# A change to a kernel

A Trainium2 kernel in raw Bass. Each change is traced through the code before it is run; then its result is given, and at the end why.

## The inputs

From the reference program:

~~~python
kernel_name = 'mk_xattn_seq_d1_seqx_r4_48f312'
~~~

The reference program's inputs, by name, type and shape:

~~~text
x: float32 [32, 256, 256]
ctx_1024: float32 [32, 77, 256]
mask_BxSxS2_bk0: bool [32, 256, 77]
L0_xattn_qn_w: float32 [256]
L0_xattn_qn_b: float32 [256]
L0_xattn_cn_w: float32 [256]
L0_xattn_cn_b: float32 [256]
L0_xattn_n2_w: float32 [256]
L0_xattn_n2_b: float32 [256]
L0_xattn_q_w: float32 [256, 256]
L0_xattn_kv_w: float32 [256, 512]
L0_xattn_proj_w: float32 [256, 256]
L0_xattn_proj_b: float32 [256]
L0_xattn_fc1_w: float32 [256, 1024]
L0_xattn_fc1_b: float32 [1024]
L0_xattn_fc2_w: float32 [1024, 256]
L0_xattn_fc2_b: float32 [256]
~~~

## The kernel

This version passes the check below. Parts that the changes do not touch are left out, as marked.

~~~python
import concourse.bass as bass
from concourse import mybir
from contextlib import ExitStack
def xattn_block(nc, x, ctx, mask, qn_w, qn_b, cn_w, cn_b, n2_w, n2_b, q_w, kv_w, proj_w, proj_b,
                fc1_w, fc1_b, fc2_w, fc2_b, out):
    F32 = mybir.dt.float32
    F32R = mybir.dt.float32r
    BF16 = mybir.dt.bfloat16
    ALU = mybir.AluOpType
    ACT = mybir.ActivationFunctionType
    X = mybir.AxisListType.X
    B, N, C = x.shape
    M = ctx.shape[1]
    HID = fc1_w.shape[1]
    H, D = 16, 16
    P = 128
    EPS = 1e-5
    SCALE = float(D) ** -0.5
    MASKED = -float(2 ** 127)
    NB = 2
    PAIRS = B // NB
    TT = NB * N // P
    KC = C // P
    HC = HID // P
    G = H * D // P
    HG = H // G
    UNITS = TT * G
    BG = NB * G
    MP = -(-M // D) * D
    NM = HG * MP // P
    HM = HG // 2 * M
    TN = TT * P
    HALF = P // 2
    K_STEPS = G + 4 + 2
    es = ExitStack()
    with es:
        def sb(name, shape, dt=F32):
            return es.enter_context(nc.sbuf_tensor(name, shape, dt))
        def sem(name):
            return es.enter_context(nc.semaphore(name))
        qw_hi, qw_lo = sb("qw_hi", [P, KC, C], F32R), sb("qw_lo", [P, KC, C], F32R)
        kvw_hi, kvw_lo = sb("kvw_hi", [P, KC, 2 * C], F32R), sb("kvw_lo", [P, KC, 2 * C], F32R)
        pw_hi, pw_lo = sb("pw_hi", [P, KC, C], F32R), sb("pw_lo", [P, KC, C], F32R)
        w1_hi, w1_lo = sb("w1_hi", [P, KC, HID], F32R), sb("w1_lo", [P, KC, HID], F32R)
        w2_hi, w2_lo = sb("w2_hi", [P, HC, C], F32R), sb("w2_lo", [P, HC, C], F32R)
        vec_rows = sb("vec_rows", [6 * KC + HC, P])
        vecs = sb("vecs", [P, 6, KC])
        fc1b = sb("fc1b", [P, HC])
        bias = sb("bias", [P, 2 * G + HC])
        bv = sb("bv", [M, C])
        projb = sb("projb", [P, C])
        fc2b = sb("fc2b", [P, C])
        ident = sb("ident", [P, P])
        ident_bf = sb("ident_bf", [P, P], BF16)
        head_of = sb("head_of", [P, HG])
        head_of4 = sb("head_of4", [P, HG // 2])
        chunk_head = sb("chunk_head", [P, NM, HG])
        neg_half = sb("neg_half", [P, TT + NB])
        eps = sb("eps", [P, TT + NB])
        NP = 4
        probs = [sb(f"probs{u}", [P, HG, MP]) for u in range(NP)]
        flat = [p[:].rearrange("p h m -> p (h m)") for p in probs]
        probsT = [sb(f"probsT{k}", [P, NM, N]) for k in range(2)]
        g_f = [sb(f"g_f{k}", [P, TN]) for k in range(2)]
        xin = [sb(f"xin{k}", [P, TT, C]) for k in range(2)]
        x1 = [sb(f"x1_{k}", [P, TT, C]) for k in range(2)]
        ctxin = sb("ctxin", [M, NB, C])
        xn = sb("xn", [P, TT, C])
        cn = sb("cn", [M, NB, C])
        stats = sb("stats", [P, TT + NB, 6])
        moms = sb("moms", [P, TT + NB, 2])
        rstd = sb("rstd", [P, TT + NB])
        stats2 = sb("stats2", [P, TT, 6])
        moms2 = sb("moms2", [P, TT, 2])
        rstd2 = sb("rstd2", [P, TT])
        hn = xn
        xT_hi, xT_lo = sb("xT_hi", [P, KC, TN], F32R), sb("xT_lo", [P, KC, TN], F32R)
        hT_hi, hT_lo = sb("hT_hi", [P, KC, TN], F32R), sb("hT_lo", [P, KC, TN], F32R)
        cT_hi, cT_lo = sb("cT_hi", [P, KC, NB * M], F32R), sb("cT_lo", [P, KC, NB * M], F32R)
        q_st = sb("q_st", [P, G, 2, TN], F32R)
        k_st = sb("k_st", [P, 2, G, NB, M])
        k_lo = sb("k_lo", [P, G, NB, M])
        kd_st = sb("kd_st", [P, BG, 2, HM], F32R)
        kd_lo = sb("kd_lo", [P, BG, HM], F32R)
        v_rows = sb("v_rows", [MP, NB * C])
        v_rep = sb("v_rep", [P, BG, NM, D])
        vd = sb("vd", [P, BG, NM, HG * D])
        mask_u8 = sb("mask_u8", [P, TT, M], mask.dtype)
        mask_b = [sb(f"mask_b{k}", [P, TT, M], BF16) for k in range(2)]
        rmax = [sb(f"rmax{k}", [P, HG]) for k in range(2)]
        carrier = sb("carrier", [P, 1])
        rsum = sb("rsum", [P, HG])
        rinv = [sb(f"rinv{k}", [P, HG]) for k in range(NP)]
        oT_hi, oT_lo = sb("oT_hi", [P, G, TN], F32R), sb("oT_lo", [P, G, TN], F32R)
        with ExitStack() as first_user:
            def raw(name, k, n):
                return first_user.enter_context(nc.sbuf_tensor(name, [P, k, n], F32))
            raw_w1, raw_w2 = raw("raw_w1", KC, HID), raw("raw_w2", HC, C)
            raw_q, raw_kv, raw_p = raw("raw_q", KC, C), raw("raw_kv", KC, 2 * C), raw("raw_p", KC, C)
        g_hi, g_lo = sb("g_hi", [P, HC, TN], F32R), sb("g_lo", [P, HC, TN], F32R)
        v_dram = nc.dram_tensor("v_dram", [2, NB * H, MP, D], F32, kind="Internal").ap()
        S = es.enter_context(nc.psum_tensor("S", [P, 2, 512], F32))
        T = [es.enter_context(nc.psum_tensor(f"T{k}", [P, 512], F32)) for k in range(2)]
        R = es.enter_context(nc.psum_tensor("R", [P, 512], F32))
        ctx_cols = R[:, 0:KC * NB * M].rearrange("p (k n) -> p k n", k=KC)
        Q = es.enter_context(nc.psum_tensor("Q", [P, 512], F32))
        F = [es.enter_context(nc.psum_tensor(f"F{k}", [P, 512], F32)) for k in range(2)]
        consts = sem("consts")
        qkv_loaded = sem("qkv_loaded")
        pw_loaded = sem("pw_loaded")
        mlp_loaded = sem("mlp_loaded")
        vecs_loaded = sem("vecs_loaded")
        rows_loaded = sem("rows_loaded")
        vecs_mm = sem("vecs_mm")
        vecs_done = sem("vecs_done")
        bias_mm = sem("bias_mm")
        w_hi_done = sem("w_hi_done")
        setup_done = sem("setup_done")
        x_loaded = sem("x_loaded")
        ctx_loaded = sem("ctx_loaded")
        mask_loaded = sem("mask_loaded")
        mask_ready = sem("mask_ready")
        stats_done = sem("stats_done")
        moms_done = sem("moms_done")
        rstd_step = sem("rstd_step")
        xn_done = sem("xn_done")
        cn_done = sem("cn_done")
        xb_done = sem("xb_done")
        cT_mm = sem("cT_mm")
        cT_hi_done = sem("cT_hi_done")
        cT_lo_done = sem("cT_lo_done")
# ... lines 132 to 135 left out
        k_step = sem("k_step")
        kd_done = sem("kd_done")
        v_mm = sem("v_mm")
        v_rows_done = sem("v_rows_done")
# ... lines 140 to 174 left out
        def least(n):
            return max(n, 0) if isinstance(n, int) else n
        def mlp_weight_part(n):
            if n < 4:
                k, cols = n // 2, slice(n % 2 * (HID // 2), (n % 2 + 1) * (HID // 2))
                return w1_hi[:, k, cols], w1_lo[:, k, cols], raw_w1[:, k, cols], k
            k = slice(n % 4 * (HC // 4), (n % 4 + 1) * (HC // 4))
            return w2_hi[:, k], w2_lo[:, k], raw_w2[:, k], None
        def min_pair(j):
            return min(j, PAIRS) if isinstance(j, int) else j
        def pairs_of(eng, body):
            body(0, 0, False, True, True)
            body(1, 1, True, True, True)
            with eng.Fori(0, PAIRS // 2 - 2) as i:
                body(2 * i + 2, 0, True, True, True)
                body(2 * i + 3, 1, True, True, True)
            body(PAIRS - 2, 0, True, True, False)
            body(PAIRS - 1, 1, True, False, False)
        block = es.enter_context(nc.Block())
        @block.sync
        def _(sp):
            def load_x(j, par):
                if not isinstance(j, int):
                    sp.wait_ge(consts, CONSTS)
                sp.wait_ge(x1_done, least(2 * (j - 1)))
                sp.dma_start(xin[par][:], x.rearrange("b (t p) c -> p (b t) c", p=P)[:, bass.ts(j, TT), :]).then_inc(x_loaded, 16)
            def load_ctx(j):
                if not isinstance(j, int):
                    sp.wait_ge(consts, CONSTS)
                sp.wait_ge(cn_done, NB * j)
                sp.dma_start(ctxin[:], ctx.rearrange("b m c -> m b c")[:, bass.ts(j, NB), :]).then_inc(ctx_loaded, 16)
            def load_mask(j):
                if not isinstance(j, int):
                    sp.wait_ge(consts, CONSTS)
                sp.wait_ge(mask_ready, j)
                sp.dma_start(mask_u8[:], mask.rearrange("b (t p) m -> p (b t) m", p=P)[:, bass.ts(j, TT), :]).then_inc(mask_loaded, 16)
            def spread_v(j, par):
                sp.wait_ge(v_rows_done, j + 1)
                sp.dma_start(v_dram[par].rearrange("x m d -> m x d"), v_rows[:].rearrange("m (x d) -> m x d", d=D)).then_inc(v_stored, 16)
                sp.wait_ge(v_stored, 16 * (j + 1))
                sp.wait_ge(vd_done, BG * j)
                sp.dma_start(v_rep[:], v_dram[par].rearrange("(g h) m d -> g (h m) d", h=HG)
                             .rearrange("g (c p) d -> p g c d", p=P)).then_inc(v_gathered, 16)
            def store(j, par, half):
                sp.wait_ge(consts, CONSTS)
                sp.wait_ge(y_done, 2 * j + half + 1)
                dst = out.rearrange("b (t p) c -> p (b t) c", p=P)
                sp.dma_start(dst[:, bass.ds(j * TT + half * 2, 2), :], x1[par][:, 2 * half:2 * half + 2]).then_inc(y_stored, 16)
            load_ctx(0)
            load_x(0, 0)
            for dst, src in ((raw_kv, kv_w), (raw_q, q_w)):
                sp.dma_start(dst[:], src.rearrange("(k p) n -> p k n", p=P)).then_inc(qkv_loaded, 16)
            load_mask(0)
            sp.wait_ge(vecs_loaded, 7 * 16)
            sp.wait_ge(qkv_loaded, 2 * 16)
            sp.dma_start(raw_p[:], proj_w.rearrange("(k p) n -> p k n", p=P)).then_inc(pw_loaded, 16)
            for dst, src in ((raw_w1, fc1_w), (raw_w2, fc2_w)):
                sp.dma_start(dst[:], src.rearrange("(k p) n -> p k n", p=P)).then_inc(mlp_loaded, 16)
            load_ctx(1)
            spread_v(0, 0)
            load_mask(1)
            def body(j, par, mlp, prep, ahead):
                if prep:
                    load_x(j + 1, 1 - par)
                if ahead:
                    load_ctx(j + 2)
                if prep:
                    spread_v(j + 1, 1 - par)
                if ahead:
                    load_mask(j + 2)
                if mlp:
                    store(j - 1, 1 - par, 0)
                    store(j - 1, 1 - par, 1)
            pairs_of(sp, body)
            store(PAIRS - 1, 1, 0)
            store(PAIRS - 1, 1, 1)
            sp.wait_ge(y_stored, 32 * PAIRS)
            sp.wait_ge(v_stored, 16 * PAIRS)
        @block.gpsimd
        def _(pool):
            pool.memset(ident[:], 0.0).then_inc(consts, 1)
            pool.memset(head_of[:], 1.0).then_inc(consts, 1)
            pool.memset(chunk_head[:], 1.0).then_inc(consts, 1)
            pool.memset(neg_half[:], -0.5).then_inc(consts, 1)
            pool.memset(eps[:], EPS).then_inc(consts, 1)
            pool.memset(v_rows[:], 0.0).then_inc(consts, 1)
            pool.memset(moms[:], 1.0).then_inc(consts, 1)
            pool.wait_ge(consts, 7)
            pool.affine_select(out=ident[:], in_=ident[:], compare_op=ALU.not_equal, fill=1.0, base=0,
                               pattern=[[-1, P]], channel_multiplier=1).then_inc(consts, 1)
            pool.affine_select(out=head_of[:], in_=head_of[:], compare_op=ALU.is_ge, fill=0.0, base=0,
                               pattern=[[-D, HG]], channel_multiplier=1).then_inc(consts, 1)
            pool.affine_select(out=chunk_head[:], in_=chunk_head[:], compare_op=ALU.is_ge, fill=0.0, base=0,
                               pattern=[[P, NM], [-MP, HG]], channel_multiplier=1).then_inc(consts, 1)
            pool.wait_ge(consts, 10)
            pool.affine_select(out=head_of[:], in_=head_of[:], compare_op=ALU.is_ge, fill=0.0, base=D - 1,
                               pattern=[[D, HG]], channel_multiplier=-1).then_inc(consts, 1)
            pool.affine_select(out=chunk_head[:], in_=chunk_head[:], compare_op=ALU.is_ge, fill=0.0, base=MP - 1,
                               pattern=[[-P, NM], [MP, HG]], channel_multiplier=-1).then_inc(consts, 1)
            pool.wait_ge(consts, 12)
            pool.tensor_tensor(head_of4[:], head_of[:, 0:HG // 2], head_of[:, HG // 2:], ALU.add).then_inc(consts, 1)
            pool.wait_ge(consts, CONSTS)
            def rstd_x(j):
                pool.wait_ge(xn_done, TT * j)
                pool.wait_ge(cn_done, NB * j)
                pool.wait_ge(moms_done, (TT + NB) * (j + 1))
                pool.tensor_tensor(rstd[:], moms[:, :, 1], eps[:], ALU.add).then_inc(rstd_step, 1)
                pool.wait_ge(rstd_step, 2 * j + 1)
                pool.tensor_tensor(rstd[:], rstd[:], neg_half[:], ALU.pow).then_inc(rstd_step, 1)
            def rstd_h(j):
                pool.wait_ge(hn_done, TT * j)
                pool.wait_ge(moms2_done, TT * (j + 1))
                pool.tensor_tensor(rstd2[:], moms2[:, :, 1], eps[:, 0:TT], ALU.add).then_inc(rstd2_step, 1)
                pool.wait_ge(rstd2_step, 2 * j + 1)
                pool.tensor_tensor(rstd2[:], rstd2[:], neg_half[:, 0:TT], ALU.pow).then_inc(rstd2_step, 1)
            def add_proj_b(j, par):
                pool.wait_ge(xn_done, TT * (j + 1))
                pool.tensor_tensor(xin[par][:], xin[par][:], projb[:].unsqueeze(1).to_broadcast([P, TT, C]),
                                   ALU.add).then_inc(xb_done, 1)
            def add_fc2_b(j, par):
                pool.wait_ge(hn_done, TT * (j + 1))
                pool.tensor_tensor(x1[par][:], x1[par][:], fc2b[:].unsqueeze(1).to_broadcast([P, TT, C]),
                                   ALU.add).then_inc(x1b_done, 1)
            def spread_k(j, bg):
                b, g = divmod(bg, G)
                pool.wait_ge(k_step, K_STEPS * (j + 1))
                pool.wait_ge(s_mm, least(UNITS * (j - 1) + 2 * bg + 2))
                for part, src in ((kd_st[:, bg, 0], k_st[:, 0, g, b]), (kd_st[:, bg, 1], k_st[:, 1, g, b]),
                                  (kd_lo[:, bg], k_lo[:, g, b])):
                    pool.tensor_tensor(part.rearrange("p (h m) -> p h m", m=M),
                                       src.unsqueeze(1).to_broadcast([P, HG // 2, M]),
                                       head_of4[:].unsqueeze(2).to_broadcast([P, HG // 2, M]), ALU.mult).then_inc(kd_done, 1)
            def spread_v(j, bg):
                pool.wait_ge(v_gathered, 16 * (j + 1))
                pool.wait_ge(o_mm, least(BG * (j - 1) + bg + 1))
                pool.tensor_tensor(vd[:, bg].rearrange("p c (h d) -> p c h d", d=D),
                                   v_rep[:, bg].unsqueeze(2).to_broadcast([P, NM, HG, D]),
                                   chunk_head[:].unsqueeze(3).to_broadcast([P, NM, HG, D]),
                                   ALU.mult).then_inc(vd_done, 1)
            def weigh(j, u):
                pool.wait_ge(rinv_done, UNITS * j + u + 1)
                p = probs[u % NP][:, :, 0:M]
                pool.tensor_tensor(p, p, rinv[u % NP][:].unsqueeze(2).to_broadcast([P, HG, M]),
                                   ALU.mult).then_inc(weighed, 1)
            rstd_x(0)
            pool.wait_ge(rows_loaded, 2 * 16)
            add_proj_b(0, 0)
            for bg in range(BG):
                spread_k(0, bg)
            for bg in range(BG):
                spread_v(0, bg)
            weigh(0, 0)
            weigh(0, 1)
            weigh(0, 2)
            def body(j, par, mlp, prep, ahead):
                weigh(j, 3)
                if prep:
                    rstd_x(j + 1)
                weigh(j, 4)
                weigh(j, 5)
                if prep:
                    add_proj_b(j + 1, 1 - par)
                if mlp:
                    add_fc2_b(j - 1, 1 - par)
                weigh(j, 6)
                if prep:
                    spread_k(j + 1, 0)
                    spread_v(j + 1, 0)
                weigh(j, 7)
                if prep:
                    spread_v(j + 1, 1)
                    spread_k(j + 1, 1)
                    spread_v(j + 1, 2)
                    spread_k(j + 1, 2)
                    weigh(j + 1, 0)
                    weigh(j + 1, 1)
                    spread_k(j + 1, 3)
                    spread_v(j + 1, 3)
                    weigh(j + 1, 2)
                rstd_h(j)
# ... lines 355 to 357 left out
        def _(act):
            for k, v in enumerate((qn_w, qn_b, cn_w, cn_b, n2_w, n2_b)):
                act.dma_start(vec_rows[k * KC:(k + 1) * KC], v.rearrange("(k p) -> k p", p=P)).then_inc(vecs_loaded, 16)
            act.dma_start(vec_rows[6 * KC:], fc1_b.rearrange("(k p) -> k p", p=P)).then_inc(vecs_loaded, 16)
            act.dma_start(projb[:], proj_b.unsqueeze(0).to_broadcast([P, C])).then_inc(rows_loaded, 16)
            act.dma_start(fc2b[:], fc2_b.unsqueeze(0).to_broadcast([P, C])).then_inc(rows_loaded, 16)
            act.wait_ge(vecs_done, 2)
            act.wait_ge(qkv_loaded, 2 * 16)
# ... lines 366 to 368 left out
            def proj_weight_high():
                act.wait_ge(pw_loaded, 16)
                act.activation(pw_hi[:], raw_p[:], ACT.Copy).then_inc(w_hi_done, 1)
            def mlp_weight_high(n):
                act.wait_ge(mlp_loaded, 2 * 16)
                hi, _, raw, k = mlp_weight_part(n)
                if n < 4:
                    act.activation(hi, raw, ACT.Copy, scale=vecs[:, 4, k:k + 1]).then_inc(w_hi_done, 1)
                else:
                    act.activation(hi, raw, ACT.Copy).then_inc(w_hi_done, 1)
            def cT_high(j):
                act.wait_ge(cT_mm, j + 1)
                act.wait_ge(k_mm, j)
                act.wait_ge(v_mm, j)
                act.activation(cT_hi[:], ctx_cols, ACT.Copy).then_inc(cT_hi_done, 1)
            def xT_high(j, k):
                act.wait_ge(xT_mm, KC * j + k + 1)
                act.wait_ge(q_mm, G * j)
                act.activation(xT_hi[:, k], R[:], ACT.Copy).then_inc(xT_hi_done, 1)
            def q_high(j, g):
                act.wait_ge(q_mm, G * j + g + 1)
                act.wait_ge(s_mm, least(UNITS * (j - 1) + 6 + 2 * g))
                for a in range(2):
                    rows = slice(a * HALF, (a + 1) * HALF)
                    act.activation(q_st[rows, g, a], Q[rows, :], ACT.Identity, bias=bias[rows, g:g + 1]).then_inc(q_hi_done, 1)
            def exp(j, u):
                act.wait_ge(shifted, UNITS * j + u + 1)
                act.activation(probs[u % NP][:, :, 0:M], probs[u % NP][:, :, 0:M], ACT.Exp, scale=SCALE).then_inc(exp_done, 1)
            def pT_copy(j, bg, s):
                n = 1 if s == 2 else 2
                act.wait_ge(pT_mm, 3 * (BG * j + bg) + s + 1)
                act.wait_ge(o_mm, least(BG * j + bg - 1))
                act.activation(probsT[bg % 2][:, 2 * s:2 * s + n], T[(3 * bg + s) % 2][:, 0:n * N].rearrange("p (c n) -> p c n", n=N),
                               ACT.Copy).then_inc(pT_done, 1)
            def high_o(j, bg):
                b, g = divmod(bg, G)
                act.wait_ge(o_mm, BG * j + bg + 1)
                act.wait_ge(proj_mm, least(2 * (j - 1) + b + 1))
                act.activation(oT_hi[:, g, b * N:(b + 1) * N], Q[:, 0:N], ACT.Copy).then_inc(o_hi_done, 1)
            def hT_high(j, k):
                act.wait_ge(setup_done, ALL_READY)
                act.wait_ge(hT_mm, KC * j + k + 1)
                act.wait_ge(f1_mm, HC * j)
                act.activation(hT_hi[:, k], F[k][:], ACT.Copy).then_inc(hT_hi_done, 1)
            def gelu(j, k):
                act.wait_ge(f1_mm, HC * j + k + 1)
                act.wait_ge(g_lo_done, least(HC * j + max(k - 1, 0)))
                act.wait_ge(f2_mm, 2 * j)
                b1 = bias[:, 2 * G + k:2 * G + k + 1]
                act.activation(g_f[k % 2][:], F[k % 2][:], ACT.Gelu, bias=b1).then_inc(gelu_done, 1)
                act.activation(g_hi[:, k], F[k % 2][:], ACT.Gelu, bias=b1).then_inc(g_hi_done, 1)
# ... lines 420 to 507 left out
            hT_high(PAIRS - 1, 0)
            hT_high(PAIRS - 1, 1)
            for k in range(HC):
                gelu(PAIRS - 1, k)
        @block.vector
        def _(dve):
            def low(dst, src, hi):
                return dve.tensor_tensor(dst, src, hi.bitcast(F32), ALU.subtract)
            def ln_stats(j, par):
                dve.wait_ge(rstd_step, 2 * j)
                dve.wait_ge(x_loaded, 16 * (j + 1))
                for t in range(TT):
                    dve.bn_stats(stats[:, t], xin[par][:, t]).then_inc(stats_done, 1)
                dve.wait_ge(ctx_loaded, 16 * (j + 1))
                for b in range(NB):
                    dve.bn_stats(stats[0:M, TT + b], ctxin[:, b]).then_inc(stats_done, 1)
            def ln_moments(j):
                dve.wait_ge(stats_done, (TT + NB) * (j + 1))
                dve.memset(carrier[:], 0.0)
                for t in range(TT):
                    dve.bn_aggr(moms[:, t], stats[:, t]).then_inc(moms_done, 1)
                for b in range(NB):
                    dve.bn_aggr(moms[0:M, TT + b], stats[0:M, TT + b]).then_inc(moms_done, 1)
            def normalise_ctx(j):
                dve.wait_ge(rstd_step, 2 * (j + 1))
                dve.wait_ge(cT_mm, j)
                for b in range(NB):
                    dve.tensor_scalar(cn[:, b], ctxin[:, b], moms[0:M, TT + b, 0:1], rstd[0:M, TT + b:TT + b + 1],
                                      ALU.subtract, ALU.mult).then_inc(cn_done, 1)
            def normalise_x(j, par):
                dve.wait_ge(rstd_step, 2 * (j + 1))
                dve.wait_ge(hT_mm, least(KC * (j - 1)))
                for t in range(TT):
                    dve.tensor_scalar(xn[:, t], xin[par][:, t], moms[:, t, 0:1], rstd[:, t:t + 1],
                                      ALU.subtract, ALU.mult).then_inc(xn_done, 1)
            def mask_bias(j, par):
                dve.wait_ge(mask_loaded, 16 * (j + 1))
                dve.wait_ge(s_mm, least(UNITS * (j - 1)))
                dve.tensor_scalar(mask_b[par][:], mask_u8[:], MASKED, None, ALU.mult).then_inc(mask_ready, 1)
            def cT_low(j):
                dve.wait_ge(cT_hi_done, j + 1)
                low(cT_lo[:], ctx_cols, cT_hi[:]).then_inc(cT_lo_done, 1)
            def xT_low(j, k):
                dve.wait_ge(xT_hi_done, KC * j + k + 1)
                low(xT_lo[:, k], R[:], xT_hi[:, k]).then_inc(xT_lo_done, 1)
            def k_evacuate(j):
                dve.wait_ge(k_mm, j + 1)
                dve.wait_ge(kd_done, 3 * BG * j)
                for g in range(G):
                    dve.tensor_scalar(k_lo[:, g].rearrange("p b m -> p (b m)"), ctx_cols[:, g],
                                      bias[:, G + g:G + g + 1], None, ALU.add).then_inc(k_step, 1)
            def k_split(j):
                dve.wait_ge(k_step, K_STEPS * j + G)
                for a in range(2):
                    rows, other = slice(a * HALF, (a + 1) * HALF), slice((1 - a) * HALF, (2 - a) * HALF)
                    dve.tensor_copy(k_st[rows, a].bitcast(F32R), k_lo[rows]).then_inc(k_step, 1)
                    dve.tensor_copy(k_st[other, a].bitcast(F32R), k_lo[rows]).then_inc(k_step, 1)
                dve.wait_ge(k_step, K_STEPS * j + G + 4)
                for a in range(2):
                    rows = slice(a * HALF, (a + 1) * HALF)
                    dve.tensor_tensor(k_lo[rows], k_lo[rows], k_st[rows, a], ALU.subtract).then_inc(k_step, 1)
            def v_evacuate(j):
                dve.wait_ge(v_mm, j + 1)
                dve.wait_ge(v_stored, 16 * j)
                dve.tensor_tensor(v_rows[0:M].rearrange("p (b c) -> p b c", c=C), Q[0:M, :].rearrange("p (b c) -> p b c", c=C),
                                  bv[:].unsqueeze(1).to_broadcast([M, NB, C]), ALU.add).then_inc(v_rows_done, 1)
            def q_low(j, g):
                dve.wait_ge(q_hi_done, 2 * (G * j + g + 1))
                for a in range(2):
                    rows, other = slice(a * HALF, (a + 1) * HALF), slice((1 - a) * HALF, (2 - a) * HALF)
                    dve.scalar_tensor_tensor(out=q_st[other, g, a], in0=Q[rows, :], scalar=bias[rows, g:g + 1],
                                             in1=q_st[rows, g, a].bitcast(F32), op0=ALU.add, op1=ALU.subtract).then_inc(q_lo_done, 1)
            def unit_views(u):
                return (S[:, :, 0:HM].rearrange("p a (h m) -> p a h m", m=M),
                        rmax[u % 2][:].rearrange("p (a h) -> p a h", a=2))
            def row_max(j, u):
                sc, mx = unit_views(u)
                dve.wait_ge(s_mm, UNITS * j + u + 1)
                dve.wait_ge(shifted, least(UNITS * j + u - 1))
                dve.tensor_reduce(mx, sc, X, ALU.max).then_inc(max_done, 1)
            def shift(j, u):
                sc, mx = unit_views(u)
                dve.wait_ge(max_done, UNITS * j + u + 1)
                dve.wait_ge(pT_mm, least(3 * (BG * j + (u - NP) // 2 + 1)))
                dve.tensor_tensor(probs[u % NP][:, :, 0:M].rearrange("p (a h) m -> p a h m", a=2), sc,
                                  mx.unsqueeze(3).to_broadcast([P, 2, HG // 2, M]), ALU.subtract).then_inc(shifted, 1)
            def row_sum(j, u):
                dve.wait_ge(exp_done, UNITS * j + u + 1)
                dve.wait_ge(rinv_done, UNITS * j + u)
                dve.tensor_reduce(rsum[:], probs[u % NP][:, :, 0:M], X, ALU.add).then_inc(sum_done, 1)
                dve.wait_ge(sum_done, UNITS * j + u + 1)
                dve.wait_ge(weighed, least(UNITS * j + u - NP + 1))
                dve.reciprocal(rinv[u % NP][:], rsum[:]).then_inc(rinv_done, 1)
            def low_o(j, bg):
                b, g = divmod(bg, G)
                cols = slice(b * N, (b + 1) * N)
                dve.wait_ge(o_hi_done, BG * j + bg + 1)
                low(oT_lo[:, g, cols], Q[:, 0:N], oT_hi[:, g, cols]).then_inc(o_lo_done, 1)
            def add_x(j, par, half):
                dve.wait_ge(proj_mm, 2 * j + half + 1)
                dve.wait_ge(xb_done, j + 1)
                dve.wait_ge(y_stored, least(32 * (j - 1)))
                dve.tensor_tensor(x1[par][:, 2 * half:2 * half + 2], Q[:].rearrange("p (t c) -> p t c", c=C),
                                  xin[par][:, 2 * half:2 * half + 2], ALU.add).then_inc(x1_done, 1)
            def h_stats(j, par, half):
                dve.wait_ge(x1_done, 2 * j + half + 1)
                dve.wait_ge(rstd2_step, 2 * j)
                for t in (2 * half, 2 * half + 1):
                    dve.bn_stats(stats2[:, t], x1[par][:, t]).then_inc(stats2_done, 1)
            def h_moments(j):
                dve.wait_ge(stats2_done, TT * (j + 1))
                dve.memset(carrier[:], 0.0)
                for t in range(TT):
                    dve.bn_aggr(moms2[:, t], stats2[:, t]).then_inc(moms2_done, 1)
            def h_normalise(j, par):
                dve.wait_ge(rstd2_step, 2 * (j + 1))
                dve.wait_ge(xT_mm, KC * min_pair(j + 2))
                for t in range(TT):
                    dve.tensor_scalar(hn[:, t], x1[par][:, t], moms2[:, t, 0:1], rstd2[:, t:t + 1],
                                      ALU.subtract, ALU.mult).then_inc(hn_done, 1)
            def hT_low(j, k):
                dve.wait_ge(hT_hi_done, KC * j + k + 1)
                low(hT_lo[:, k], F[k][:], hT_hi[:, k]).then_inc(hT_lo_done, 1)
            def g_low(j, k):
                dve.wait_ge(gelu_done, HC * j + k + 1)
                dve.wait_ge(g_hi_done, HC * j + k + 1)
                low(g_lo[:, k], g_f[k % 2][:], g_hi[:, k]).then_inc(g_lo_done, 1)
            def add_x1(j, par, half):
                dve.wait_ge(f2_mm, 2 * j + half + 1)
                dve.wait_ge(x1b_done, j + 1)
                dve.tensor_tensor(x1[par][:, 2 * half:2 * half + 2], F[half][:].rearrange("p (t c) -> p t c", c=C),
                                  x1[par][:, 2 * half:2 * half + 2], ALU.add).then_inc(y_done, 1)
            def weight_low(lo, raw, hi, nw, k, n):
                dve.wait_ge(w_hi_done, n)
                dve.scalar_tensor_tensor(out=lo, in0=raw, scalar=vecs[:, nw, k:k + 1], in1=hi.bitcast(F32),
                                         op0=ALU.mult, op1=ALU.subtract).then_inc(setup_done, 1)
            def proj_weight_low():
                dve.wait_ge(w_hi_done, 2 * KC + 1)
                low(pw_lo[:], raw_p[:], pw_hi[:]).then_inc(setup_done, 1)
            def mlp_weight_low(n):
                hi, lo, raw, k = mlp_weight_part(n)
                if n < 4:
                    weight_low(lo, raw, hi, 4, k, 2 * KC + 1 + n + 1)
                else:
                    dve.wait_ge(w_hi_done, 2 * KC + 1 + n + 1)
                    low(lo, raw, hi).then_inc(setup_done, 1)
            def fc1_bias_evacuate():
                dve.wait_ge(bias_mm, 3)
                dve.tensor_tensor(bias[:, 2 * G:], F[0][:, 2 * G:2 * G + HC], fc1b[:], ALU.add).then_inc(setup_done, 1)
            for u in range(NP):
                dve.memset(probs[u][:], 0.0).then_inc(setup_done, 1)
            dve.wait_ge(consts, CONSTS)
            dve.tensor_copy(ident_bf[:], ident[:]).then_inc(setup_done, 1)
            ln_stats(0, 0)
# ... lines 662 to 809 left out
                g_low(PAIRS - 1, k)
            add_x1(PAIRS - 1, 1, 0)
            add_x1(PAIRS - 1, 1, 1)
        @block.tensor
        def _(pe):
            def product(dst, terms, inc=None):
                n = 0
                for (a_hi, a_lo), (b_hi, b_lo) in terms:
                    for a, b in ((a_hi, b_hi), (a_hi, b_lo), (a_lo, b_hi)):
                        last = pe.matmul(dst, a, b, start=(n == 0), stop=(n == 3 * len(terms) - 1))
                        n += 1
                return last
            def cT(j):
                pe.wait_ge(cn_done, NB * (j + 1))
                for k in range(KC):
                    for b in range(NB):
                        last = pe.transpose(ctx_cols[:, k, b * M:(b + 1) * M], cn[:, b, k * P:(k + 1) * P], ident[0:M, 0:M])
                last.then_inc(cT_mm, 1)
            def xT(j, k):
                pe.wait_ge(xn_done, TT * (j + 1))
                for t in range(TT):
                    last = pe.transpose(R[:, t * P:(t + 1) * P], xn[:, t, k * P:(k + 1) * P], ident[:])
                last.then_inc(xT_mm, 1)
            def k_proj(j):
                pe.wait_ge(cT_lo_done, j + 1)
                for g in range(G):
                    cols = slice(g * P, (g + 1) * P)
                    last = product(ctx_cols[:, g],
                                   [((kvw_hi[:, k, cols], kvw_lo[:, k, cols]), (cT_hi[:, k], cT_lo[:, k])) for k in range(KC)])
                last.then_inc(k_mm, 1)
            def v_proj(j):
                pe.wait_ge(cT_lo_done, j + 1)
                for b in range(NB):
                    rows = slice(b * M, (b + 1) * M)
                    last = product(Q[0:M, b * C:(b + 1) * C],
                                   [((cT_hi[:, k, rows], cT_lo[:, k, rows]), (kvw_hi[:, k, C:], kvw_lo[:, k, C:])) for k in range(KC)])
                last.then_inc(v_mm, 1)
            def q_proj(j, g):
                pe.wait_ge(xT_lo_done, KC * (j + 1))
                cols = slice(g * P, (g + 1) * P)
                product(Q[:], [((qw_hi[:, k, cols], qw_lo[:, k, cols]), (xT_hi[:, k], xT_lo[:, k]))
                               for k in range(KC)]).then_inc(q_mm, 1)
            def scores(j, par, u):
                bg, t = divmod(u, 2)
                b, g = divmod(bg, G)
                tok = slice((2 * b + t) * P, (2 * b + t + 1) * P)
                pe.wait_ge(q_lo_done, 2 * (G * j + g + 1))
                pe.wait_ge(kd_done, 3 * (BG * j + bg + 1))
                pe.wait_ge(mask_ready, j + 1)
                pe.wait_ge(shifted, UNITS * j + u)
                for a in range(2):
                    dst = S[:, a, 0:HM]
                    rows = slice(a * HALF, (a + 1) * HALF)
                    pe.matmul(dst.rearrange("p (h m) -> p h m", m=M), ident_bf[:],
                              mask_b[par][:, 2 * b + t].unsqueeze(1).to_broadcast([P, HG // 2, M]), start=True, stop=False)
                    pe.matmul(dst, q_st[:, g, a, tok], kd_st[:, bg, a], start=False, stop=False)
                    last = pe.matmul(dst, q_st[rows, g, a, tok], kd_lo[rows, bg], start=False, stop=True)
                last.then_inc(s_mm, 1)
            def pT(j, bg, s):
                pe.wait_ge(weighed, UNITS * j + 2 * bg + 2)
                step = 3 * bg + s
                pe.wait_ge(pT_done, least(3 * BG * j + step - 1))
                for c in range(2 * s, min(2 * s + 2, NM)):
                    for t in range(2):
                        at = (c % 2) * N + t * P
                        last = pe.transpose(T[step % 2][:, at:at + P], flat[(2 * bg + t) % NP][:, c * P:(c + 1) * P], ident[:])
                last.then_inc(pT_mm, 1)
            def attend(j, bg):
                pe.wait_ge(vd_done, BG * j + bg + 1)
                pe.wait_ge(pT_done, 3 * (BG * j + bg) + 3)
                for c in range(NM):
                    last = pe.matmul(Q[:, 0:N], vd[:, bg, c], probsT[bg % 2][:, c], start=(c == 0), stop=(c == NM - 1))
                last.then_inc(o_mm, 1)
            def project(j, half):
                pe.wait_ge(setup_done, QKV_READY + 1)
                pe.wait_ge(o_lo_done, BG * j + 2 * half + 2)
                for t in (2 * half, 2 * half + 1):
                    tok = slice(t * P, (t + 1) * P)
                    last = product(Q[:, (t % 2) * C:(t % 2 + 1) * C],
                                   [((oT_hi[:, g, tok], oT_lo[:, g, tok]), (pw_hi[:, g], pw_lo[:, g])) for g in range(G)])
                last.then_inc(proj_mm, 1)
            def hT(j, k):
                pe.wait_ge(setup_done, ALL_READY)
                pe.wait_ge(hn_done, TT * (j + 1))
                pe.wait_ge(y_done, 2 * j)
                for t in range(TT):
                    last = pe.transpose(F[k][:, t * P:(t + 1) * P], hn[:, t, k * P:(k + 1) * P], ident[:])
                last.then_inc(hT_mm, 1)
            def fc1(j, k):
                pe.wait_ge(hT_lo_done, KC * (j + 1))
                if k >= 2:
                    pe.wait_ge(g_hi_done, least(HC * j + k - 1))
                cols = slice(k * P, (k + 1) * P)
                product(F[k % 2][:], [((w1_hi[:, c, cols], w1_lo[:, c, cols]), (hT_hi[:, c], hT_lo[:, c]))
                                      for c in range(KC)]).then_inc(f1_mm, 1)
            def fc2(j, t):
                pe.wait_ge(g_hi_done, HC * j + 7 + t // 2)
                pe.wait_ge(g_lo_done, HC * (j + 1))
                tok = slice(t * P, (t + 1) * P)
                last = product(F[t // 2][:, (t % 2) * C:(t % 2 + 1) * C],
                               [((g_hi[:, k, tok], g_lo[:, k, tok]), (w2_hi[:, k], w2_lo[:, k])) for k in range(HC)])
                if t % 2:
                    last.then_inc(f2_mm, 1)
            def bias_columns(raw, nb, at, cnt):
                for m in range(cnt):
                    for k in range(KC):
                        last = pe.matmul(F[0][:, at + m:at + m + 1], raw[:, k, m * P:(m + 1) * P], vecs[:, nb, k:k + 1],
                                         start=(k == 0), stop=(k == KC - 1))
                return last
            def fc1_bias():
                pe.wait_ge(mlp_loaded, 2 * 16)
                bias_columns(raw_w1, 5, 2 * G, HC).then_inc(bias_mm, 1)
            pe.wait_ge(consts, CONSTS)
            pe.wait_ge(vecs_loaded, 7 * 16)
            nv = 6 * KC + HC
# ... lines 925 to 930 left out
            for k in range(KC):
                last = pe.matmul(F[1][0:M, 0:C], vecs[:, 3, k:k + 1].to_broadcast([P, M]), raw_kv[:, k, C:],
                                 start=(k == 0), stop=(k == KC - 1))
            last.then_inc(bias_mm, 1)
            pe.wait_ge(cT_lo_done, 1)
            xT(0, 0)
# ... lines 937 to 954 left out
            def body(j, par, mlp, prep, ahead):
# ... lines 956 to 975 left out
                if prep:
                    pe.wait_ge(xT_lo_done, KC * (j + 1))
                    cT(j + 1)
                pe.wait_ge(o_lo_done, BG * j + 1)
                attend(j, 1)
                if mlp:
                    fc1(j - 1, 3)
                if prep:
                    pe.wait_ge(cT_lo_done, j + 2)
                    k_proj(j + 1)
                pe.wait_ge(o_lo_done, BG * j + 2)
                project(j, 0)
                if prep:
# ... lines 989 to 1003 left out
                    q_proj(j + 1, 0)
                pT(j, 2, 1)
                if mlp:
                    fc1(j - 1, 6)
                    fc1(j - 1, 7)
                pT(j, 2, 2)
                if prep:
                    pe.wait_ge(q_lo_done, 2 * (G * (j + 1) + 1))
                    q_proj(j + 1, 1)
                    scores(j + 1, 1 - par, 0)
                if mlp:
                    fc2(j - 1, 0)
                    fc2(j - 1, 1)
                pT(j, 3, 0)
                if prep:
                    scores(j + 1, 1 - par, 1)
                pT(j, 3, 1)
                if prep:
                    pe.wait_ge(q_lo_done, 2 * G * (j + 2))
                else:
                    pe.wait_ge(x1_done, 2 * j + 1)
                attend(j, 2)
                pT(j, 3, 2)
                if prep:
                    scores(j + 1, 1 - par, 2)
                pe.wait_ge(o_lo_done, BG * j + 3)
                attend(j, 3)
                if prep:
                    scores(j + 1, 1 - par, 3)
                if mlp:
                    fc2(j - 1, 2)
                pe.wait_ge(o_lo_done, BG * j + 4)
                project(j, 1)
                if prep:
                    pT(j + 1, 0, 0)
                if mlp:
                    fc2(j - 1, 3)
                if prep:
                    pT(j + 1, 0, 1)
            pairs_of(pe, body)
            last_pair = PAIRS - 1
            hT(last_pair, 0)
            hT(last_pair, 1)
            for k in range(HC):
                fc1(last_pair, k)
            for t in range(TT):
                fc2(last_pair, t)
CONSTS = 13
QKV_READY = 4 + 1 + 4 + 2
ALL_READY = QKV_READY + 1 + 8 + 1
_INS = ['x', 'ctx_1024', 'mask_BxSxS2_bk0', 'L0_xattn_qn_w', 'L0_xattn_qn_b', 'L0_xattn_cn_w', 'L0_xattn_cn_b',
        'L0_xattn_n2_w', 'L0_xattn_n2_b', 'L0_xattn_q_w', 'L0_xattn_kv_w', 'L0_xattn_proj_w', 'L0_xattn_proj_b',
        'L0_xattn_fc1_w', 'L0_xattn_fc1_b', 'L0_xattn_fc2_w', 'L0_xattn_fc2_b']
def kernel(**inputs):
    import numpy as _np
    import concourse.bacc as _bacc
    from concourse import mybir as _mybir
    from concourse.bass_utils import run_bass_kernel_spmd as _run
    nc = _bacc.Bacc("TRN2", target_bir_lowering=False, num_devices=1)
    arrays, args = {}, []
    for name in _INS:
        a = _np.ascontiguousarray(inputs[name])
        arrays[f"in_{name}"] = a
        args.append(nc.dram_tensor(f"in_{name}", a.shape, _mybir.dt.from_np(a.dtype), kind="ExternalInput").ap())
    shape = arrays["in_x"].shape
    args.append(nc.dram_tensor("out_0", shape, _mybir.dt.float32, kind="ExternalOutput").ap())
    xattn_block(nc, *args)
    r = _run(nc, [arrays], core_ids=[0])
    return r.results[0]["out_0"]
~~~

## The check

Each version is built for the chip and then run in the instruction-level simulator with its race detector on. The run must end, and the outputs must be finite and agree with the reference within bounds. A version can fail by a data race, a semaphore race, a deadlock, NaN or inf, wrong values, a read of memory that it has not written, or a refusal by the build. The simulator fills memory that was never written with NaN and refuses most reads of bytes that still belong to an earlier tile.

## Change 1, to the kernel above

~~~diff
--- before.py
+++ after.py
@@ -81,7 +81,7 @@
         k_st = sb("k_st", [P, 2, G, NB, M])
         k_lo = sb("k_lo", [P, G, NB, M])
         kd_st = sb("kd_st", [P, BG, 2, HM], F32R)
-        kd_lo = sb("kd_lo", [P, BG, HM], F32R)
+        kd_lo = sb("kd_lo", [P, BG, 2, HM], F32R)
         v_rows = sb("v_rows", [MP, NB * C])
         v_rep = sb("v_rep", [P, BG, NM, D])
         vd = sb("vd", [P, BG, NM, HG * D])
@@ -299,11 +299,15 @@
                 b, g = divmod(bg, G)
                 pool.wait_ge(k_step, K_STEPS * (j + 1))
                 pool.wait_ge(s_mm, least(UNITS * (j - 1) + 2 * bg + 2))
-                for part, src in ((kd_st[:, bg, 0], k_st[:, 0, g, b]), (kd_st[:, bg, 1], k_st[:, 1, g, b]),
-                                  (kd_lo[:, bg], k_lo[:, g, b])):
+                for part, src in ((kd_st[:, bg, 0], k_st[:, 0, g, b]), (kd_st[:, bg, 1], k_st[:, 1, g, b])):
                     pool.tensor_tensor(part.rearrange("p (h m) -> p h m", m=M),
                                        src.unsqueeze(1).to_broadcast([P, HG // 2, M]),
                                        head_of4[:].unsqueeze(2).to_broadcast([P, HG // 2, M]), ALU.mult).then_inc(kd_done, 1)
+                for a in range(2):
+                    own = head_of[:, a * (HG // 2):(a + 1) * (HG // 2)]
+                    pool.tensor_tensor(kd_lo[:, bg, a].rearrange("p (h m) -> p h m", m=M),
+                                       k_lo[:, g, b].unsqueeze(1).to_broadcast([P, HG // 2, M]),
+                                       own.unsqueeze(2).to_broadcast([P, HG // 2, M]), ALU.mult).then_inc(kd_done, 1)
             def spread_v(j, bg):
                 pool.wait_ge(v_gathered, 16 * (j + 1))
                 pool.wait_ge(o_mm, least(BG * (j - 1) + bg + 1))
@@ -552,7 +556,7 @@
                 low(xT_lo[:, k], R[:], xT_hi[:, k]).then_inc(xT_lo_done, 1)
             def k_evacuate(j):
                 dve.wait_ge(k_mm, j + 1)
-                dve.wait_ge(kd_done, 3 * BG * j)
+                dve.wait_ge(kd_done, 4 * BG * j)
                 for g in range(G):
                     dve.tensor_scalar(k_lo[:, g].rearrange("p b m -> p (b m)"), ctx_cols[:, g],
                                       bias[:, G + g:G + g + 1], None, ALU.add).then_inc(k_step, 1)
@@ -854,16 +858,15 @@
                 b, g = divmod(bg, G)
                 tok = slice((2 * b + t) * P, (2 * b + t + 1) * P)
                 pe.wait_ge(q_lo_done, 2 * (G * j + g + 1))
-                pe.wait_ge(kd_done, 3 * (BG * j + bg + 1))
+                pe.wait_ge(kd_done, 4 * (BG * j + bg + 1))
                 pe.wait_ge(mask_ready, j + 1)
                 pe.wait_ge(shifted, UNITS * j + u)
                 for a in range(2):
                     dst = S[:, a, 0:HM]
-                    rows = slice(a * HALF, (a + 1) * HALF)
                     pe.matmul(dst.rearrange("p (h m) -> p h m", m=M), ident_bf[:],
                               mask_b[par][:, 2 * b + t].unsqueeze(1).to_broadcast([P, HG // 2, M]), start=True, stop=False)
                     pe.matmul(dst, q_st[:, g, a, tok], kd_st[:, bg, a], start=False, stop=False)
-                    last = pe.matmul(dst, q_st[rows, g, a, tok], kd_lo[rows, bg], start=False, stop=True)
+                    last = pe.matmul(dst, q_st[:, g, a, tok], kd_lo[:, bg, a], start=False, stop=True)
                 last.then_inc(s_mm, 1)
             def pT(j, bg, s):
                 pe.wait_ge(weighed, UNITS * j + 2 * bg + 2)
~~~

### Trace

1. The hunks in order.
- Hunk 1: `kd_lo` grows from `[P, BG, HM]` to `[P, BG, 2, HM]`, F32R, SBUF.
- Hunk 2: `spread_k` on GpSimd keeps two writes of `kd_st` and replaces the one `kd_lo` write by two, masked by column halves of `head_of`; `kd_done` gets 4 increments per call.
- Hunk 3: `k_evacuate` waits `kd_done >= 4 * BG * j`.
- Hunk 4: `scores` waits `kd_done >= 4 * (BG * j + bg + 1)`; the third matmul into `S[:, a, 0:HM]` reads all 128 partitions of `q_st[:, g, a, tok]` and `kd_lo[:, bg, a]`.

2. Numbers. G = 2, HG = 8, BG = 4, HALF = 64. `UNITS * j + 2 * bg + 2` implies UNITS = 8, so TT = 4, N = 256, TN = 512. `Q[0:M, b * C:(b + 1) * C]` over 512 columns gives C = 256, KC = 2; `HC * j + 7` gives HC = 8. `pT` has steps of 2, 2 and 1 chunks, so NM = 5 = 8·MP/128, MP = 80, M between 65 and 80, HM = 4M between 260 and 320.

3. What `q_st` holds. `q_high` writes `q_st[rows, g, a]` with the high part of channels `rows`; `q_low` writes `q_st[other, g, a]` with the low part of the same channels. Slot a therefore has all 128 partitions written before `pe.wait_ge(q_lo_done, 2 * (G * j + g + 1))` passes, and the second matmul already reads the same full slice. No unwritten byte of `q_st` is read.

4. The masks. `head_of` starts at 1; the first select keeps p − 16h ≥ 0, the second 15 − p + 16h ≥ 0, so `head_of[p, h]` is 1 for p // 16 = h. For a = 0, `own = head_of[:, 0:4]`: partitions 0–63 select head p // 16, partitions 64–127 are all zero. For a = 1, `own = head_of[:, 4:8]`: partitions 64–127 select column p // 16 − 4, partitions 0–63 zero. `head_of4` is the sum of the two halves, so on `rows` it equals `own`.

5. Is the product unchanged? Old: sum over p in `rows` of q_hi[p]·k_lo[p]·head_of4[p, h]. New: the same terms, plus sum over p in `other` of q_lo·(k_lo[p]·0). Is k_lo finite on `other`? `k_evacuate` writes `k_lo[:, g]` on all partitions and `k_split` subtracts on both halves, so yes; q_lo is finite as well. The added terms are exact zeros. For p = 70, a = 0: `kd_lo[70, bg, 0]` = 0 in all HM columns; for a = 1 it holds k_lo[70] in head block 0, matching q_hi of channel 70. The scores agree with the passing version.

6. Who writes `head_of` before the new read? The second select increments `consts`; `pool.wait_ge(consts, 12)` and `pool.wait_ge(consts, CONSTS)` precede every `spread_k`. The increments number 7 + 3 + 2 + 1 = 13 = CONSTS. Nothing writes `head_of` afterwards.

7. `kd_done` for `scores`. GpSimd alone increments it, four per `spread_k`, in order bg = 0..3 for each pair. Does the value 4(4j + bg + 1) mean call (j, bg) is complete? The Trainium skill, GPSIMD Engine Reference, states that each core starts the next instruction as soon as it finishes its share of the one before and an instruction completes once all eight cores are done, while warning that consecutive instructions are no barrier between cores. Since each core finishes earlier shares first, n completions cover the first n instructions. j = 0, u = 0: 4, after `spread_k(0, 0)`. j = 0, u = 7: bg = 3, 16. j = 1, u = 2: bg = 1, 24 = 16 + 8, after `spread_k(1, 1)`. Last pair, u = 7: 16·PAIRS, the total issued, since `spread_k(j + 1, ·)` runs for every body with prep true, up to j + 1 = PAIRS − 1.

8. `kd_done` for `k_evacuate`. It overwrites `k_lo`, which the new instructions read. j = 0 waits 0; j = 1 waits 16, the end of `spread_k(0, 3)`; j = 2 waits 32. `k_split(j)` overwrites `k_st` after `k_step >= K_STEPS * j + G`, which follows that wait. Both waits name the same program points as before, so no new cycle forms among the printed lines. Any further wait on `kd_done` in the omitted lines (partly left out: body) is not visible.

9. Write after read on `kd_lo`. `scores` of pair j − 1, units 2bg and 2bg + 1, read `kd_lo[:, bg, a]`; `spread_k` waits `s_mm >= UNITS * (j - 1) + 2 * bg + 2`. For j = 1, bg = 0 that is 2; for bg = 3 it is 8. `s_mm` is incremented on the last matmul, the a = 1 `kd_lo` one, and the Trainium skill, TensorE: Matmul & The Clock Gate, states that matmuls end in program order, so the a = 0 reads are covered too. The source side is held by `k_step >= K_STEPS * (j + 1)`, after the final subtract.

10. Neighbours on GpSimd. The four instructions write disjoint regions, `kd_st[:, bg, 0]`, `kd_st[:, bg, 1]`, `kd_lo[:, bg, 0]`, `kd_lo[:, bg, 1]`, and none reads another's output. The following `spread_v` and `weigh` touch `vd`, `v_rep`, `chunk_head`, `probs`, `rinv`. The cross-core warning finds no read-after-write pair here.

11. Operands. All GpSimd operands are SBUF; `own` is [128, 4] broadcast to [128, 4, M], the shape of the `head_of4` broadcast, starting at an fp32 element offset of 0 or 4. The matmul has K = 128, stationary [128, 128] F32R, moving [128, HM] F32R, output at most 320 columns in bank a of `S`; start flags are untouched. The half-height row tile disappears, so all three matmuls use the full array.

12. Space. Growth is BG·HM·4 = 16·HM, 4160 to 5120 bytes. The layout aliases `g_hi`/`g_lo` onto the raw weights, so a sum is formed, at M = 80, bytes per partition. Weights: 4096 + 8192 + 4096 + 16384 + 16384 = 49152. Small constants: about 4800. `probs` 10240, `probsT` 10240, `g_f` 4096, `xin` 8192, `x1` 8192, `ctxin` 2048, `xn` 4096, `cn` 2048: 49152. Statistics about 350. `xT` 8192, `hT` 8192, `cT` 2560, `q_st` 8192, `k_st` 2560, `k_lo` 1280, `kd_st` 10240, new `kd_lo` 10240: 51456. `v_rows` 2048, `v_rep` 1280, `vd` 10240, masks 1600, row vectors about 230, `oT` 8192: 23590. Subtotal about 178500. `g_hi` + `g_lo` add 32768, more than the 24576 of raw weights: about 211270. The Trainium skill, SBUF — State Buffer, gives 224 KiB less 16 KiB scratch, about 208 KiB. The margin is about 1700 bytes at the largest M, before padding; at M = 77 about 2500.

13. Aliasing. The larger `kd_lo` shifts the raw tensors and `g_hi` by the same amount, as both begin after `oT_lo`; their overlap with each other stays as it was.

14. Weighing. Values, counts and orderings all close. The riskiest new access is the full-height read of `kd_lo[:, bg, a]`, closed by `pe.wait_ge(kd_done, 4 * (BG * j + bg + 1))` and by the zeros of `own`. The remaining exposure is the thin SBUF margin under allocation padding. The forecast is a pass, with a refusal for space the next most likely outcome.

Verdict before the run: it passes the check (chance of passing: 82 in 100).

### Result

The version passed the check. It also gave the right result on a Trainium2 chip.

## Why change 1 passed

A near version failed with a data race:

~~~text
RaceCondition: Serialization hazard (Pool instruction with Q7 core 4 writing SBUF partitions 64-79 then Pool instruction with Q7 core 0 writing SBUF partitions 64-79): the earlier instruction is Pool instruction #11 and engine Pool is only synchronized with Pool instructions through #4 when the current instruction issues; two Q7 cores both reading, or both writing, the same 16 SBUF partitions at the same time can corrupt data and hang the Pool engine (seen on trn2 hardware). Make the Pool engine wait for the earlier instruction's completion before it issues the current one.
Earlier instruction:
[cut]
~~~

From that version to this one (the hunks that bear on the fault; 2 others are left out):

~~~diff
--- before.py
+++ after.py
@@ -260,8 +260,5 @@
             pool.memset(v_rows[:], 0.0).then_inc(consts, 1)
             pool.memset(moms[:], 1.0).then_inc(consts, 1)
-            for a in range(2):
-                other = slice((1 - a) * HALF, (2 - a) * HALF)
-                pool.memset(kd_lo[other, :, a].bitcast(F32), 0.0).then_inc(consts, 1)
-            pool.wait_ge(consts, 9)
+            pool.wait_ge(consts, 7)
             pool.affine_select(out=ident[:], in_=ident[:], compare_op=ALU.not_equal, fill=1.0, base=0,
                                pattern=[[-1, P]], channel_multiplier=1).then_inc(consts, 1)
@@ -308,8 +305,8 @@
                                        head_of4[:].unsqueeze(2).to_broadcast([P, HG // 2, M]), ALU.mult).then_inc(kd_done, 1)
                 for a in range(2):
-                    rows = slice(a * HALF, (a + 1) * HALF)
-                    pool.tensor_tensor(kd_lo[rows, bg, a].rearrange("p (h m) -> p h m", m=M),
-                                       k_lo[rows, g, b].unsqueeze(1).to_broadcast([HALF, HG // 2, M]),
-                                       head_of4[rows].unsqueeze(2).to_broadcast([HALF, HG // 2, M]), ALU.mult).then_inc(kd_done, 1)
+                    own = head_of[:, a * (HG // 2):(a + 1) * (HG // 2)]
+                    pool.tensor_tensor(kd_lo[:, bg, a].rearrange("p (h m) -> p h m", m=M),
+                                       k_lo[:, g, b].unsqueeze(1).to_broadcast([P, HG // 2, M]),
+                                       own.unsqueeze(2).to_broadcast([P, HG // 2, M]), ALU.mult).then_inc(kd_done, 1)
             def spread_v(j, bg):
                 pool.wait_ge(v_gathered, 16 * (j + 1))
~~~

The third score matmul now reads all 128 partitions of `kd_lo[:, bg, a]`, so the half that meets the low part of q in `q_st` must hold zeros. The passing version gets them from `own = head_of[:, a * (HG // 2):(a + 1) * (HG // 2)]`, which is zero on that half, in a full-height write. The wait `4 * (BG * j + bg + 1)` covers all four writes.

The near version zeroed that half with `pool.memset(kd_lo[other, :, a].bitcast(F32), 0.0)`; for a = 0 the operand starts at partition 64. The rule comes from the message: two Q7 cores may not both read, or both write, the same 16 partitions at once, even in different tensors. Cores are counted from the operand's start partition, so core 0 writes 64-79 while core 4 of an earlier memset starting at 0 may still be writing them, with no wait between. The earlier #11 is likely the `moms` memset, since #5 to #11 makes seven memsets.

That memset also stands in the passing kernel. There every printed Pool operand starts at partition 0, so one core serves each 16 partitions in order. The near version's `kd_lo[rows, bg, a]` write for a = 1, unwaited behind `kd_st` writes, has the same shape (not run).

The trace in hindsight. Steps 4, 5 and 7 decided it: the zeros of `own` and the recounted `kd_done` values hold. Step 10 closed on disjoint bytes and no read-after-write pair; what keeps the Pool neighbours safe is the common start partition 0, which the trace never tested. Step 12 has one false figure, "at M = 77 about 2500": the M-dependent tensors shrink by 356 bytes per unit of M, 1068 in all, so the margin is about 2700 (about 1600 at M = 80). The result settles the SBUF doubt and the unseen `kd_done` waits of step 8. Step 2 inferred shapes from index arithmetic.

To carry over. When a change adds or reshapes a GpSimd compute instruction, compare its operands' start partitions with those of the Pool instructions not yet waited on. A different start can put two Q7 cores on the same 16 partitions, both reading or both writing, even when the tensors are disjoint.
